# A change to a kernel

A Trainium2 kernel in raw Bass. Each change is traced through the code before it is run; then its result is given, and at the end why.

## The kernel

This version passes the check below. Parts that the changes do not touch are left out, as marked.

~~~python
import concourse.bass as bass
from concourse import mybir
from contextlib import ExitStack
import numpy as np
P = 128
NB, T, D = 8, 128, 512
NT = NB * T
C = D // P
HALF = 512
E, R = 8, 16
F = 1376
FC = (F + P - 1) // P
FR = F - (FC - 1) * P
FG = F // R
HQ, HK, DH = 32, 8, 128
REP = HQ // HK
PAGES, PSIZE, NPP = 64, 32, 16
L = NPP * PSIZE
KC = L // P
KEYS = L + T
NGP = HK // 2
UNITS = 2 * NB
EPS = 1e-6
SCALE = 1.0 / float(np.sqrt(DH))
NEG = -1e30
TWO_PI = 2.0 * np.pi
ROUND = 1.5 * 2.0 ** 23
# ... lines 28 to 30 left out
K_ID, K_BM, K_IO, K_E, K_FR, K_P, K_END = 0, 128, 136, 648, 656, 720, 721
# ... lines 32 to 41 left out
ALU = mybir.AluOpType
ACT = mybir.ActivationFunctionType
AX = mybir.AxisListType
def build(nc, a, out):
    with ExitStack() as ctx:
        def sb(name, shape, dt=fp32):
            return ctx.enter_context(nc.sbuf_tensor(name, shape, dt))
# ... lines 49 to 52 left out
        ident_r = sb("ident_r", [P, P], fp32r)
        x_scratch = nc.dram_tensor("x_scratch", (NB, P, 2, C, T), fp32, kind="Internal").ap()
        tab_scratch = nc.dram_tensor("tab_scratch", (NB, P, 4, DH), fp32, kind="Internal").ap()
        banks = ctx.enter_context(nc.psum_tensor("banks", [P, 8, 512], fp32))
        with ExitStack() as early:
            def early_sb(name, shape):
                return early.enter_context(nc.sbuf_tensor(name, shape, fp32))
# ... lines 60 to 65 left out
def layers012(nc, a, const, xT_b, acc, ints, q_w, k_w, banks):
    ident = const[:, K_ID:K_BM]
    blockmask = const[:, K_BM:K_IO]
    def bank(n):
        return banks[:, n, :]
    with ExitStack() as part1:
        ctx = part1
        def sb(name, shape, dt=fp32, stack=ctx):
            return stack.enter_context(nc.sbuf_tensor(name, shape, dt))
        def sem(name):
            return ctx.enter_context(nc.semaphore(name))
        xT_a = acc[:, :, :].rearrange("p b d -> p (b d)").rearrange("p (c t) -> p c t", c=C)
        RAW = 8
# ... lines 79 to 130 left out
        def rows(src, n, m=P):
            return src[n * P:n * P + m, :]
        def blockwise(dst, n, m=P):
            return dst[:, :, n * P:n * P + m]
# ... lines 135 to 154 left out
        def fr(n):
            return P if n < FC - 1 else FR
# ... lines 157 to 209 left out
        AD_TAIL = [g for g, (k, n) in enumerate(groups) if k == "ad" and 4 * n + 4 > FC - 1][0]
        GATHERED = 16 * (6 * NB + 2 * NB)
        block = ctx.enter_context(nc.Block())
        @block.sync
        def _(sp):
            sp.dma_start(const[:, :], a["shape_constants"]).then_inc(consts_in, 16)
            for k, g in sorted(ring_groups.items()):
                if k >= RAW:
                    prev = ring_groups[k - RAW]
                    sp.wait_ge(tr_filled[prev % 2], prev // 2 + 1)
                dst, src = load_of(g)
                sp.dma_start(dst, src).then_inc(raw_in[k % RAW], 16)
# ... lines 222 to 232 left out
                def row(name):
                    return a[name][0][bass.ds(k, 1)].rearrange("o r d -> (o r) d")
# ... lines 235 to 273 left out
            def all_copied(g):
                pe.wait_ge(tr_evac[0], (g + 1) // 2)
                pe.wait_ge(tr_evac[1], g // 2)
# ... lines 277 to 356 left out
        def _(act):
            for g in range(0, END0, 2):
                copy_out(act, g)
            act.wait_ge(router_d, 1)
            nc.scalar.activation(rt[:, 0, :, 1], rt[:, 0, :, 0], ACT.Exp).then_inc(router_exp, 1)
            act.wait_ge(gateT_filled, 1)
            nc.scalar.mul(xT_b[:, 0, 0:HALF], bank(5), 2.0)
            nc.scalar.mul(xT_b[:, 0, HALF:], bank(6), 2.0).then_inc(gateT_evac, 1)
            for g in range(END0 + END0 % 2, END1, 2):
                copy_out(act, g)
            for n in range(2 * FC):
                m = fr(n % FC)
                act.wait_ge(gu_filled, n + 1)
                if n >= 2:
                    act.wait_ge(gu_evac, n - 1)
                nc.scalar.activation(silu[0:m, n % 2, :], bank(2 + 2 * (n % 2))[0:m, :], ACT.Silu).then_inc(silu_done, 1)
# ... lines 373 to 384 left out
            def per_tile(col):
                return col.to_broadcast([P, NB, E])
# ... lines 387 to 414 left out
            def block_of(x, k):
                return x[:, k % C, (k // C % 2) * HALF:(k // C % 2 + 1) * HALF]
            def residual(k, dst, src):
                dve.wait_ge(lin_filled, k + 1)
                nc.vector.tensor_tensor(block_of(dst, k), bank(6 + k % 2), block_of(src, k), ALU.add).then_inc(lin_evac, 1)
# ... lines 420 to 457 left out
def attention_setup(nc, const, xT, ints, q_w, k_w, banks, acc, lens, ident_r, x_scratch, tab_scratch):
    ident = const[:, K_ID:K_BM]
    def bank(n):
        return banks[:, n, :]
    with ExitStack() as ctx:
        def sb(name, shape, dt=fp32):
            return ctx.enter_context(nc.sbuf_tensor(name, shape, dt))
        def sem(name):
            return ctx.enter_context(nc.semaphore(name))
# ... lines 467 to 476 left out
        def _(sp):
            sp.wait_ge(split_ready, 1)
            for b in range(NB):
                sp.dma_start(x_scratch[b], xs[:, :, :, b * T:(b + 1) * T].bitcast(fp32)).then_inc(stored, 16)
            sp.wait_ge(tabs_ready, 2)
            sp.dma_start(tab_scratch.rearrange("b p k d -> p b k d"), tabs[:, :, :, :]).then_inc(stored, 16)
            sp.wait_ge(stored, 16 * (NB + 1))
        @block.tensor
        def _(pe):
            for t in range(NB):
                for c in range(C):
                    last = pe.transpose(bank(t)[:, c * P:(c + 1) * P], xT[:, c, t * T:(t + 1) * T], ident)
                last.then_inc(x_filled, 1)
        @block.scalar
        def _(act):
            nc.scalar.copy(xs[:, 0, :, :], xT[:, :, :]).then_inc(hi_ready, 1)
            act.wait_ge(ang_ready, 1)
            nc.scalar.activation(ang[:, 0:2, :], ang[:, 0:2, :], ACT.Sin).then_inc(sin_ready, 1)
            for t in range(NB):
                act.wait_ge(x_filled, t + 1)
                nc.scalar.copy(acc[:, t, :], bank(t)).then_inc(x_evac, 1)
# ... lines 498 to 500 left out
            def link(ins):
                n[0] += 1
                ins.then_inc(step, 1)
                dve.wait_ge(step, n[0])
# ... lines 505 to 528 left out
            def rows_of(x, lo):
                return x[:, lo:lo + h].rearrange("p (o i) -> p o i", o=1).to_broadcast([P, NB, h])
# ... lines 531 to 536 left out
def attention(nc, a, out, const, banks, acc, lens, ident_r, x_scratch, tab_scratch):
    ident = const[:, K_ID:K_BM]
    key_index = const[:, K_IO:K_E]
    def bank(n):
        return banks[:, n, :]
    QP, OUT, SNEW = bank(0), bank(2), bank(5)
    flat01 = banks[:, 0:2, :].rearrange("p n c -> p (n c)")
    QK5 = flat01[:, 0:5 * DH].rearrange("p (h d) -> p h d", h=5)
    KV = bank(1)[:, 0:2 * DH]
    VN = bank(1)[:, DH:2 * DH]
    KTN = bank(1)[:, 2 * DH:4 * DH].rearrange("p (k t) -> p k t", k=2)
    KTC = bank(6)
    QTH, QTL = bank(7), bank(0)
    P_HI, P_LO = (bank(6), bank(0)), (bank(7), bank(1))
    with ExitStack() as ctx:
        def sb(name, shape, dt=fp32):
            return ctx.enter_context(nc.sbuf_tensor(name, shape, dt))
        RING = 4
# ... lines 555 to 560 left out
        tab = sb("tab", [P, 4, DH])
# ... lines 562 to 564 left out
        mask = sb("mask", [P, L])
        unused = sb("unused", [P, REP])
        ss = sb("ss", [P, 3, 5])
        idle = sb("idle", [P, 1])
        half_power = sb("half_power", [P, 5])
        qn = sb("qn", [P, 5, DH])
        rope_a = sb("rope_a", [P, 5, DH])
        rope_b = sb("rope_b", [P, 5, DH])
        sq = rope_b
        qr = sb("qr", [P, 2, 5, DH], fp32r)
        qT = [sb(f"qT{s}", [P, 2, REP, T], fp32r) for s in range(2)]
        kT = [sb(f"kT{s}", [P, 2, KEYS], fp32r) for s in range(2)]
        v_new = [sb(f"v_new{s}", [P, DH]) for s in range(2)]
        v = [sb(f"v{s}", [P, 2, KC + 1, DH], fp32r) for s in range(2)]
        probs = sb("probs", [P, REP, KEYS])
        p_hi = sb("p_hi", [P, REP, KEYS], fp32r)
        p_lo = sb("p_lo", [P, REP, KEYS], fp32r)
        stat = sb("stat", [P, 3, REP])
        sums = sb("sums", [P, 4, REP])
        pT = [sb(f"pT{s}", [P, 2, REP * T], fp32r) for s in range(2)]
        oT = sb("oT", [P, 2, REP * T], fp32r)
        count = {}
        def sem(name, n=0):
            s = ctx.enter_context(nc.semaphore(name))
            if n:
                count[s.name] = n
            return s
# ... lines 592 to 597 left out
        squared = sem("squared", 1)
        summed, ms_ready = sem("summed", 1), sem("ms_ready", 1)
        inv_rms = sem("inv_rms", 1)
        qn_ready = sem("qn_ready", 1)
        crossed = sem("crossed", 1)
        rotated, qr_hi = sem("rotated", 1), sem("qr_hi", 1)
        roped = sem("roped", 1)
        v_hi, v_ready = sem("v_hi", 1), sem("v_ready", 1)
        ktc_filled, ktc_hi, ktc_evac = sem("ktc_filled", 1), sem("ktc_hi", 1), sem("ktc_evac", 1)
        qt_filled, qt_evac = sem("qt_filled", 1), sem("qt_evac", 1)
        snew_filled = sem("snew_filled", 1)
        s_filled = sem("s_filled", REP)
        newmax = sem("newmax", 2)
        masked = sem("masked", REP)
        exp_done = sem("exp_done", REP)
        total, inverse = sem("total", 1), sem("inverse", 1)
        p_hi_ready, p_split = sem("p_hi_ready", REP), sem("p_split", REP)
        pt_filled = sem("pt_filled", KC + 1)
        p_hi_evac, p_lo_evac = sem("p_hi_evac", KC + 1), sem("p_lo_evac", KC + 1)
        pv_done = sem("pv_done", KC + 1)
        o_hi, o_ready = sem("o_hi", 1), sem("o_ready", 1)
        out_filled, out_evac = sem("out_filled", 1), sem("out_evac", 1)
        def wait(eng, s, u, n=None):
            k = count[s.name]
            eng.wait_ge(s, (u + 2) * k + (k if n is None else n))
        def before_first(eng, sems):
            for s in sems:
                eng.sem_inc(s, 2 * count[s.name])
        def row_count(u, n):
            return (u + 2) * (n // 2)
        def loops(eng, prepare, front, unit, tail):
            with eng.Fori(0, NGP) as g:
                prepare(g)
                u0 = g * UNITS
                front(u0, 0)
                unit(u0, 0, 0, False, True)
                with eng.Fori(0, NB - 1) as b:
                    u = u0 + 2 * b
                    unit(u + 1, 1, b, True, True)
                    unit(u + 2, 0, b + 1, True, True)
                unit(u0 + UNITS - 1, 1, NB - 1, True, False)
                tail(u0 + UNITS - 1, 1, NB - 1)
        def pt_slot_free(eng, u, c):
            if c < 2:
                wait(eng, pv_done, u - 1)
            else:
                wait(eng, pv_done, u, c - 1)
        def flat(x):
            return x.rearrange("p h t -> p (h t)")
        block = ctx.enter_context(nc.Block())
        @block.sync
        def _(sp):
            sp.dma_start(pages[:, :], a["itok_Bx16_0_63"].rearrange("(o b) n -> o (b n)", o=1)).then_inc(pages_in, 16)
            sp.wait_ge(pages_in, 16)
            wq = a["L3_cond_Wq"].rearrange("(g n p) d -> g n p d", g=NGP, p=P)
            wk = a["L3_cond_Wk"].rearrange("(g n p) d -> g n p d", g=NGP, p=P)
            wv = a["L3_cond_Wv"].rearrange("(g n p) d -> g n p d", g=NGP, p=P)
            wo = a["L3_cond_Wo"].rearrange("(o p) (g j k) -> g o j p k", p=P, g=NGP, j=2)
            cache = {"k": a["L3_cond_k_cache"], "v": a["L3_cond_v_cache"]}
            with sp.Fori(0, NGP) as g:
                for n in range(20):
                    if n < 8:
                        src = wq[bass.ds(g, 1), n]
                    elif n < 12:
                        src = (wk if n < 10 else wv)[bass.ds(g, 1), n % 2]
                    else:
                        src = wo[bass.ds(g, 1), (n - 12) // 2, n % 2]
                    sp.wait_ge(wt_filled, g * 20 + n + 1)
                    sp.dma_start(w_raw[:, n % RING, :], src.rearrange("o p d -> (o p) d")).then_inc(w_in[n % RING], 16)
                with sp.Fori(0, NB) as b:
                    u = g * UNITS + 2 * b
                    row_pages = [sp.value_load(pages[0:1, bass.ds(b * NPP + n, 1)], min_val=0, max_val=PAGES - 1) for n in range(NPP)]
                    def gather(dst, kind, s):
                        for n in range(NPP):
                            sp.dma_start(dst[PSIZE * (n % 4):PSIZE * (n % 4 + 1), n // 4, :, :],
                                         cache[kind][bass.ds(row_pages[n], 1), :, bass.ds(2 * g, 2), :].rearrange("o s h d -> (o s) h d")).then_inc(s, 16)
                    wait(sp, proj_filled, u - 1)
                    sp.dma_start(xb[:, :, :, :].bitcast(fp32), x_scratch[bass.ds(b, 1)].rearrange("o p k c t -> (o p) k c t")).then_inc(row_in, 16)
                    wait(sp, qr_hi, u - 1)
                    sp.dma_start(tab[:, :, :], tab_scratch[bass.ds(b, 1)].rearrange("o p k d -> (o p) k d")).then_inc(row_in, 16)
                    wait(sp, ktc_filled, u - 1)
                    gather(k_raw, "k", k_in)
                    wait(sp, masked, u - 1)
                    sp.dma_start(len_b[:, :], lens[:, bass.ds(b, 1)]).then_inc(len_in, 16)
                    wait(sp, v_ready, u - 1)
                    gather(v_raw, "v", v_in)
            wait(sp, out_evac, NGP * UNITS - 1)
            sp.dma_start(out.rearrange("b t d -> t b d"), acc[:, :, :]).then_inc(out_stored, 16)
            sp.wait_ge(out_stored, 16)
        @block.tensor
        def _(pe):
            before_first(pe, [proj_filled, ktc_filled, qt_filled, snew_filled, s_filled, pt_filled, pv_done, out_filled])
            pe.sem_inc(wt_filled, RING)
            def product(dst, w, x, start, stop):
                pe.matmul(dst, w[0], x[0], start=start, stop=False)
                pe.matmul(dst, w[0], x[1], start=False, stop=False)
                return pe.matmul(dst, w[1], x[0], start=False, stop=stop)
            def halves(x, *at):
                return x[(slice(None), 0) + at], x[(slice(None), 1) + at]
            def turn(dst, src, identity=ident_r[:, :]):
                return pe.transpose(dst.bitcast(fp32r), src, identity)
            def prepare(g):
                for n in range(20):
                    pe.wait_ge(w_in[n % RING], (g * 5 + n // RING + 1) * 16)
                    if n < 2:
                        wait(pe, (p_hi_evac, p_lo_evac)[n], g * UNITS - 1)
                    else:
                        pe.wait_ge(wt_lo, g * 20 + n - 1)
                    for c in range(C):
                        last = pe.transpose(bank(6 + n % 2)[:, c * P:(c + 1) * P], w_raw[:, n % RING, c * P:(c + 1) * P], ident)
                    last.then_inc(wt_filled, 1)
                pe.wait_ge(wt_lo, (g + 1) * 20)
            def project(u, j):
                if j == 0:
                    pe.wait_ge(row_in, row_count(u, 32))
                wait(pe, qt_evac, u - 1)
                for c in range(C):
                    product(QP, halves(xb, c), halves(wqT, c, slice(j * REP * DH, (j + 1) * REP * DH)), c == 0, c == C - 1)
                for c in range(C):
                    last = product(KV, halves(xb, c), halves(wkvT, c, j), c == 0, c == C - 1)
                last.then_inc(proj_filled, 1)
            def cached_keys(u, j):
                if j == 0:
                    pe.wait_ge(k_in, row_count(u, 16 * NPP))
                for c in range(KC):
                    last = pe.transpose(KTC[:, c * P:(c + 1) * P], k_raw[:, c, j, :], ident)
                last.then_inc(ktc_filled, 1)
            def queries(u):
                wait(pe, roped, u)
                for h in range(REP):
                    turn(QTH[:, h * T:(h + 1) * T], qr[:, 0, h, :])
                for h in range(REP):
                    turn(QTL[:, h * T:(h + 1) * T], qr[:, 1, h, :])
                for k in range(2):
                    last = turn(KTN[:, k, :], qr[:, k, REP, :])
                last.then_inc(qt_filled, 1)
            def scores(u, s):
                q, k = qT[s], kT[s]
                wait(pe, qt_evac, u)
                wait(pe, ktc_evac, u)
                wait(pe, exp_done, u - 1)
                for h in range(REP):
                    last = product(SNEW[:, h * T:(h + 1) * T], halves(q, h), halves(k, slice(L, KEYS)), True, True)
                last.then_inc(snew_filled, 1)
                for h in range(REP):
                    if h < 2:
                        wait(pe, masked, u - 1, h + 3)
                    else:
                        wait(pe, masked, u, h - 1)
                    product(bank(3 + h % 2), halves(q, h), halves(k, slice(0, L)), True, True).then_inc(s_filled, 1)
            def values(u, j, c):
                wait(pe, p_hi_evac, u, c + 1)
                wait(pe, p_lo_evac, u, c + 1)
                product(OUT, halves(v[j], c), halves(pT[c % 2]), c == 0, c == KC).then_inc(pv_done, 1)
            def attend(u, j, follow):
                wait(pe, p_split, u)
                wait(pe, v_ready, u)
                wait(pe, out_evac, u - 1)
                for c in range(KC + 1):
                    if c == 1 and follow:
                        wait(pe, qn_ready, u + 2)
                    if c >= 2:
                        wait(pe, p_hi_evac, u, c - 1)
                        wait(pe, p_lo_evac, u, c - 1)
                    for half, dst in ((p_hi, P_HI), (p_lo, P_LO)):
                        for h in range(REP):
                            last = turn(dst[c % 2][:, h * T:(h + 1) * T], half[:, h, c * P:(c + 1) * P])
                    last.then_inc(pt_filled, 1)
                    if c >= 1:
                        values(u, j, c - 1)
                values(u, j, KC)
            def project_out(u, j):
                wait(pe, o_ready, u)
                for h in range(REP):
                    last = product(OUT, halves(oT, slice(h * T, (h + 1) * T)), halves(woT, j * REP + h), h == 0, h == REP - 1)
                last.then_inc(out_filled, 1)
            def front(u, j):
                project(u, j)
                cached_keys(u, j)
                queries(u)
            def tail(u, j, b):
                attend(u, j, False)
                project_out(u, j)
            def unit(u, j, b, attend_last, follow):
                if follow:
                    project(u + 1, 1 - j)
                scores(u, j)
                if attend_last:
                    attend(u - 1, 1 - j, follow)
                if follow:
                    cached_keys(u + 1, 1 - j)
                    queries(u + 1)
                if attend_last:
                    project_out(u - 1, 1 - j)
            loops(pe, prepare, front, unit, tail)
        @block.scalar
        def _(act):
            before_first(act, [squared, v_hi, ktc_hi, qt_evac, exp_done, p_hi_ready, p_hi_evac, o_hi])
            def prepare(g):
                for n in range(20):
                    act.wait_ge(wt_filled, g * 20 + n + 1 + RING)
                    nc.scalar.copy(place_of_weights(n, wqT, wkvT, woT)[:, 0], bank(6 + n % 2).rearrange("p (c t) -> p c t", c=C)).then_inc(wt_hi, 1)
            def squares(u, j):
                wait(act, proj_filled, u)
                wait(act, v_ready, u - 2)
                nc.scalar.copy(v_new[j][:, :], VN)
                wait(act, rotated, u - 1)
                nc.scalar.activation(sq[:, :, :], QK5, ACT.Square).then_inc(squared, 1)
            def cached_keys(u, j):
                wait(act, ktc_filled, u)
                wait(act, s_filled, u - 2)
                nc.scalar.copy(kT[j][:, 0, 0:L], KTC).then_inc(ktc_hi, 1)
            def queries(u, j):
                wait(act, qt_filled, u)
                nc.scalar.copy(flat(qT[j][:, 0, :, :]), QTH)
                nc.scalar.copy(flat(qT[j][:, 1, :, :]), QTL)
                nc.scalar.copy(kT[j][:, :, L:KEYS], KTN).then_inc(qt_evac, 1)
            def scale_probs(u, heads):
                wait(act, inverse, u)
                wait(act, pt_filled, u - 1)
                for h in heads:
                    nc.scalar.activation(p_hi[:, h, :], probs[:, h, :], ACT.Copy, scale=sums[:, 3, h:h + 1]).then_inc(p_hi_ready, 1)
            def split_values(u, j):
                if j == 0:
                    act.wait_ge(v_in, row_count(u, 16 * NPP))
                wait(act, pv_done, u - 2)
                wait(act, v_ready, u - 2)
                nc.scalar.copy(v[j][:, 0, 0:KC, :], v_raw[:, :, j, :])
                nc.scalar.copy(v[j][:, 0, KC, :], v_new[j][:, :]).then_inc(v_hi, 1)
            def exps(u, h):
                wait(act, masked, u, h + 1)
                nc.scalar.activation(probs[:, h, 0:L], probs[:, h, 0:L], ACT.Exp, bias=stat[:, 2, h:h + 1], scale=-1.0,
                                     accum_out=sums[:, 0, h:h + 1])
                nc.scalar.activation(probs[:, h, L:KEYS], SNEW[:, h * T:(h + 1) * T], ACT.Exp, bias=stat[:, 2, h:h + 1], scale=SCALE,
                                     accum_out=sums[:, 1, h:h + 1]).then_inc(exp_done, 1)
            def probs_out(u, c):
                wait(act, pt_filled, u, c + 1)
                pt_slot_free(act, u, c)
                nc.scalar.copy(pT[c % 2][:, 0, :], P_HI[c % 2]).then_inc(p_hi_evac, 1)
            def output(u):
                wait(act, pv_done, u)
                wait(act, out_filled, u - 1)
                nc.scalar.copy(oT[:, 0, :], OUT).then_inc(o_hi, 1)
            def front(u, j):
                squares(u, j)
                cached_keys(u, j)
                queries(u, j)
            def tail(u, j, b):
                for c in range(KC + 1):
                    probs_out(u, c)
                output(u)
            def unit(u, j, b, attend_last, follow):
                if follow:
                    squares(u + 1, 1 - j)
                exps(u, 0)
                exps(u, 1)
                for c in range(KC + 1):
                    if attend_last:
                        probs_out(u - 1, c)
                    if c < 2:
                        exps(u, 2 + c)
                if attend_last:
                    output(u - 1)
                if follow:
                    cached_keys(u + 1, 1 - j)
                scale_probs(u, (0, 1))
                if follow:
                    queries(u + 1, 1 - j)
                scale_probs(u, (2, 3))
                split_values(u, j)
            loops(act, prepare, front, unit, tail)
        @block.gpsimd
        def _(pool):
            before_first(pool, [inv_rms, crossed, rotated, qr_hi, roped, v_ready])
            pool.memset(half_power[:, :], -0.5).then_inc(power_set, 1)
            pool.wait_ge(power_set, 1)
            def carry_wait():
                nc.gpsimd.tensor_tensor(idle[:, :], half_power[:, 0:1], half_power[:, 0:1], ALU.add)
            def front(u, j):
                if j == 0:
                    pool.wait_ge(row_in, row_count(u, 32))
                wait(pool, ms_ready, u)
                wait(pool, qn_ready, u - 1)
                nc.gpsimd.tensor_tensor(ss[:, 2, :], ss[:, 1, :], half_power[:, :], ALU.pow).then_inc(inv_rms, 1)
                wait(pool, qn_ready, u)
                h = DH // 2
                nc.gpsimd.tensor_tensor(rope_a[:, 0:REP, :], qn[:, 0:REP, :], tab[:, 0:1, :].to_broadcast([P, REP, DH]), ALU.mult)
                nc.gpsimd.tensor_tensor(rope_a[:, REP, :], qn[:, REP, :], tab[:, 1, :], ALU.mult)
                for lo, of in ((0, h), (h, 0)):
                    nc.gpsimd.tensor_tensor(rope_b[:, 0:REP, lo:lo + h], qn[:, 0:REP, of:of + h], tab[:, 2:3, lo:lo + h].to_broadcast([P, REP, h]), ALU.mult)
                    last = nc.gpsimd.tensor_tensor(rope_b[:, REP, lo:lo + h], qn[:, REP, of:of + h], tab[:, 3, lo:lo + h], ALU.mult)
                last.then_inc(crossed, 1)
                wait(pool, crossed, u)
                nc.gpsimd.tensor_tensor(rope_a[:, :, :], rope_a[:, :, :], rope_b[:, :, :], ALU.add).then_inc(rotated, 1)
                wait(pool, rotated, u)
                wait(pool, qt_filled, u - 1)
                carry_wait()
                nc.gpsimd.tensor_copy(qr[:, 0, :, :], rope_a[:, :, :]).then_inc(qr_hi, 1)
                wait(pool, qr_hi, u)
                nc.gpsimd.tensor_tensor(qr[:, 1, :, :], rope_a[:, :, :], qr[:, 0, :, :].bitcast(fp32), ALU.subtract).then_inc(roped, 1)
            def split_values(u, j):
                wait(pool, v_hi, u)
                nc.gpsimd.tensor_tensor(v[j][:, 1, 0:KC, :], v_raw[:, :, j, :], v[j][:, 0, 0:KC, :].bitcast(fp32), ALU.subtract)
                nc.gpsimd.tensor_tensor(v[j][:, 1, KC, :], v_new[j][:, :], v[j][:, 0, KC, :].bitcast(fp32), ALU.subtract).then_inc(v_ready, 1)
            def nothing(*_):
                pass
            def unit(u, j, b, attend_last, follow):
                if follow:
                    front(u + 1, 1 - j)
                split_values(u, j)
            loops(pool, nothing, front, unit, nothing)
        @block.vector
        def _(dve):
            before_first(dve, [summed, ms_ready, qn_ready, ktc_evac, newmax, masked, total, inverse,
                               p_split, p_lo_evac, o_ready, out_evac])
            def prepare(g):
                for n in range(20):
                    dve.wait_ge(wt_hi, g * 20 + n + 1)
                    w = place_of_weights(n, wqT, wkvT, woT)
                    nc.vector.tensor_tensor(w[:, 1], bank(6 + n % 2).rearrange("p (c t) -> p c t", c=C), w[:, 0].bitcast(fp32), ALU.subtract).then_inc(wt_lo, 1)
            def mean_squares(u):
                wait(dve, squared, u)
                nc.vector.tensor_reduce(ss[:, 0, :], sq[:, :, :], AX.X, ALU.add).then_inc(summed, 1)
                wait(dve, summed, u)
                wait(dve, inv_rms, u - 1)
                nc.vector.tensor_scalar(ss[:, 1, :], ss[:, 0, :], 1.0 / DH, EPS, ALU.mult, ALU.add).then_inc(ms_ready, 1)
            def normed(u):
                wait(dve, inv_rms, u)
                wait(dve, rotated, u - 1)
                nc.vector.tensor_tensor(qn[:, :, :], QK5, ss[:, 2, :].rearrange("p (h o) -> p h o", o=1).to_broadcast([P, 5, DH]), ALU.mult).then_inc(qn_ready, 1)
            def new_maxima(u, s):
                if s == 0:
                    dve.wait_ge(len_in, row_count(u, 16))
                    nc.vector.tensor_scalar(mask[:, :], key_index, len_b[:, 0:1], NEG, ALU.is_ge, ALU.mult).then_inc(mask_ready, 1)
                    dve.wait_ge(mask_ready, (u + 2) // 2)
                wait(dve, snew_filled, u)
                wait(dve, exp_done, u - 1)
                nc.vector.tensor_reduce(stat[:, 0, :], SNEW.rearrange("p (h k) -> p h k", h=REP), AX.X, ALU.max).then_inc(newmax, 1)
                wait(dve, newmax, u, 1)
                nc.vector.tensor_scalar(stat[:, 1, :], stat[:, 0, :], -SCALE, None, ALU.mult).then_inc(newmax, 1)
                wait(dve, newmax, u, 2)
            def maxima(u, h):
                wait(dve, p_split, u - 1, h + 1)
                wait(dve, s_filled, u, h + 1)
                nc.vector.memset(unused[:, h:h + 1], 0.0)
                nc.vector.tensor_tensor_reduce(out=probs[:, h, 0:L], in0=bank(3 + h % 2), in1=mask[:, :], scale=-SCALE,
                                               scalar=stat[:, 1, h:h + 1], op0=ALU.add, op1=ALU.min,
                                               accum_out=stat[:, 2, h:h + 1]).then_inc(masked, 1)
            def inverse_sums(u):
                wait(dve, exp_done, u)
                nc.vector.tensor_tensor(sums[:, 2, :], sums[:, 0, :], sums[:, 1, :], ALU.add).then_inc(total, 1)
                wait(dve, total, u)
                nc.vector.reciprocal(sums[:, 3, :], sums[:, 2, :]).then_inc(inverse, 1)
            def split_probs(u, heads):
                for h in heads:
                    wait(dve, p_hi_ready, u, h + 1)
                    nc.vector.scalar_tensor_tensor(p_lo[:, h, :], probs[:, h, :], sums[:, 3, h:h + 1], p_hi[:, h, :].bitcast(fp32),
                                                   ALU.mult, ALU.subtract).then_inc(p_split, 1)
            def probs_out(u, c):
                wait(dve, pt_filled, u, c + 1)
                pt_slot_free(dve, u, c)
                nc.vector.tensor_copy(pT[c % 2][:, 1, :], P_LO[c % 2]).then_inc(p_lo_evac, 1)
            def output(u):
                wait(dve, o_hi, u)
                nc.vector.tensor_tensor(oT[:, 1, :], OUT, oT[:, 0, :].bitcast(fp32), ALU.subtract).then_inc(o_ready, 1)
            def add_out(u, b):
                wait(dve, out_filled, u)
                wait(dve, out_evac, u - 1)
                o = acc[:, bass.ds(b, 1), :].rearrange("p o d -> p (o d)")
                nc.vector.tensor_tensor(o, OUT, o, ALU.add).then_inc(out_evac, 1)
            def cached_keys(u, s):
                wait(dve, ktc_hi, u)
                nc.vector.tensor_tensor(kT[s][:, 1, 0:L], KTC, kT[s][:, 0, 0:L].bitcast(fp32), ALU.subtract).then_inc(ktc_evac, 1)
            def front(u, j):
                mean_squares(u)
                normed(u)
                cached_keys(u, j)
            def tail(u, j, b):
                for c in range(KC + 1):
                    probs_out(u, c)
                output(u)
                add_out(u, b)
            def unit(u, j, b, attend_last, follow):
                if follow:
                    mean_squares(u + 1)
                new_maxima(u, j)
                maxima(u, 0)
                if follow:
                    normed(u + 1)
                for h in range(1, REP):
                    maxima(u, h)
                if attend_last:
                    for c in range(KC + 1):
                        probs_out(u - 1, c)
                    output(u - 1)
                inverse_sums(u)
                if follow:
                    cached_keys(u + 1, 1 - j)
                split_probs(u, (0, 1))
                if attend_last:
                    add_out(u - 1, b if j == 1 else b - 1)
                split_probs(u, (2, 3))
            loops(dve, prepare, front, unit, tail)
_INS = ['x', 'itok_B_0_7', 'itok_B_2_6', 'itok_B_0_23', 'itok_Bx16_0_63', 'itok_B_207_1644', 'L0_cond_W', 'L0_cond_Wr', 'L0_cond_A',
        'L0_cond_B', 'L1_cond_W_gate', 'L1_cond_W_up', 'L1_cond_W_down', 'L1_cond_A_gate', 'L1_cond_B_gate', 'L1_cond_A_up',
# ... lines 1003 to 1005 left out
def kernel(**inputs):
# ... lines 1007 to 1014 left out
    for name, x in given.items():
        arrays[f"in_{name}"] = x
        args[name] = nc.dram_tensor(f"in_{name}", x.shape, _mybir.dt.from_np(x.dtype), kind="ExternalInput").ap()
    out = nc.dram_tensor("out_0", (NB, T, D), _mybir.dt.float32, kind="ExternalOutput").ap()
# ... lines 1019 to 1022 left out
~~~

## The check

Each version is built for the chip and then run in the instruction-level simulator with its race detector on. The run must end, and the outputs must be finite and agree with the reference within bounds. A version can fail by a data race, a semaphore race, a deadlock, NaN or inf, wrong values, a read of memory that it has not written, or a refusal by the build. The simulator fills memory that was never written with NaN and refuses most reads of bytes that still belong to an earlier tile.

## Change 1, to the kernel above

~~~diff
--- before.py
+++ after.py
@@ -544,10 +544,9 @@
     QK5 = flat01[:, 0:5 * DH].rearrange("p (h d) -> p h d", h=5)
     KV = bank(1)[:, 0:2 * DH]
     VN = bank(1)[:, DH:2 * DH]
-    KTN = bank(1)[:, 2 * DH:4 * DH].rearrange("p (k t) -> p k t", k=2)
-    KTC = bank(6)
-    QTH, QTL = bank(7), bank(0)
-    P_HI, P_LO = (bank(6), bank(0)), (bank(7), bank(1))
+    KTN = bank(1)[:, 2 * DH:2 * DH + T]
+    QT, KTC = bank(6), bank(7)
+    PT = (bank(6), bank(7))
     with ExitStack() as ctx:
         def sb(name, shape, dt=fp32):
             return ctx.enter_context(nc.sbuf_tensor(name, shape, dt))
@@ -565,20 +564,16 @@
         mask = sb("mask", [P, L])
         unused = sb("unused", [P, REP])
         ss = sb("ss", [P, 3, 5])
-        idle = sb("idle", [P, 1])
         half_power = sb("half_power", [P, 5])
         qn = sb("qn", [P, 5, DH])
-        rope_a = sb("rope_a", [P, 5, DH])
+        qr = sb("qr", [P, 5, DH])
         rope_b = sb("rope_b", [P, 5, DH])
         sq = rope_b
-        qr = sb("qr", [P, 2, 5, DH], fp32r)
         qT = [sb(f"qT{s}", [P, 2, REP, T], fp32r) for s in range(2)]
         kT = [sb(f"kT{s}", [P, 2, KEYS], fp32r) for s in range(2)]
         v_new = [sb(f"v_new{s}", [P, DH]) for s in range(2)]
         v = [sb(f"v{s}", [P, 2, KC + 1, DH], fp32r) for s in range(2)]
-        probs = sb("probs", [P, REP, KEYS])
-        p_hi = sb("p_hi", [P, REP, KEYS], fp32r)
-        p_lo = sb("p_lo", [P, REP, KEYS], fp32r)
+        probs = [sb(f"probs{s}", [P, REP, KEYS]) for s in range(2)]
         stat = sb("stat", [P, 3, REP])
         sums = sb("sums", [P, 4, REP])
         pT = [sb(f"pT{s}", [P, 2, REP * T], fp32r) for s in range(2)]
@@ -600,18 +595,17 @@
         inv_rms = sem("inv_rms", 1)
         qn_ready = sem("qn_ready", 1)
         crossed = sem("crossed", 1)
-        rotated, qr_hi = sem("rotated", 1), sem("qr_hi", 1)
-        roped = sem("roped", 1)
+        rotated = sem("rotated", 1)
         v_hi, v_ready = sem("v_hi", 1), sem("v_ready", 1)
         ktc_filled, ktc_hi, ktc_evac = sem("ktc_filled", 1), sem("ktc_hi", 1), sem("ktc_evac", 1)
-        qt_filled, qt_evac = sem("qt_filled", 1), sem("qt_evac", 1)
+        qt_filled, qt_hi, qt_evac = sem("qt_filled", 1), sem("qt_hi", 1), sem("qt_evac", 1)
         snew_filled = sem("snew_filled", 1)
         s_filled = sem("s_filled", REP)
         newmax = sem("newmax", 2)
         masked = sem("masked", REP)
         exp_done = sem("exp_done", REP)
         total, inverse = sem("total", 1), sem("inverse", 1)
-        p_hi_ready, p_split = sem("p_hi_ready", REP), sem("p_split", REP)
+        scaled = sem("scaled", REP)
         pt_filled = sem("pt_filled", KC + 1)
         p_hi_evac, p_lo_evac = sem("p_hi_evac", KC + 1), sem("p_lo_evac", KC + 1)
         pv_done = sem("pv_done", KC + 1)
@@ -673,7 +667,7 @@
                                          cache[kind][bass.ds(row_pages[n], 1), :, bass.ds(2 * g, 2), :].rearrange("o s h d -> (o s) h d")).then_inc(s, 16)
                     wait(sp, proj_filled, u - 1)
                     sp.dma_start(xb[:, :, :, :].bitcast(fp32), x_scratch[bass.ds(b, 1)].rearrange("o p k c t -> (o p) k c t")).then_inc(row_in, 16)
-                    wait(sp, qr_hi, u - 1)
+                    wait(sp, crossed, u - 1)
                     sp.dma_start(tab[:, :, :], tab_scratch[bass.ds(b, 1)].rearrange("o p k d -> (o p) k d")).then_inc(row_in, 16)
                     wait(sp, ktc_filled, u - 1)
                     gather(k_raw, "k", k_in)
@@ -694,14 +688,10 @@
                 return pe.matmul(dst, w[1], x[0], start=False, stop=stop)
             def halves(x, *at):
                 return x[(slice(None), 0) + at], x[(slice(None), 1) + at]
-            def turn(dst, src, identity=ident_r[:, :]):
-                return pe.transpose(dst.bitcast(fp32r), src, identity)
             def prepare(g):
                 for n in range(20):
                     pe.wait_ge(w_in[n % RING], (g * 5 + n // RING + 1) * 16)
-                    if n < 2:
-                        wait(pe, (p_hi_evac, p_lo_evac)[n], g * UNITS - 1)
-                    else:
+                    if n >= 2:
                         pe.wait_ge(wt_lo, g * 20 + n - 1)
                     for c in range(C):
                         last = pe.transpose(bank(6 + n % 2)[:, c * P:(c + 1) * P], w_raw[:, n % RING, c * P:(c + 1) * P], ident)
@@ -710,7 +700,7 @@
             def project(u, j):
                 if j == 0:
                     pe.wait_ge(row_in, row_count(u, 32))
-                wait(pe, qt_evac, u - 1)
+                wait(pe, qn_ready, u - 1)
                 for c in range(C):
                     product(QP, halves(xb, c), halves(wqT, c, slice(j * REP * DH, (j + 1) * REP * DH)), c == 0, c == C - 1)
                 for c in range(C):
@@ -723,49 +713,38 @@
                     last = pe.transpose(KTC[:, c * P:(c + 1) * P], k_raw[:, c, j, :], ident)
                 last.then_inc(ktc_filled, 1)
             def queries(u):
-                wait(pe, roped, u)
+                wait(pe, rotated, u)
+                wait(pe, qt_evac, u - 1)
                 for h in range(REP):
-                    turn(QTH[:, h * T:(h + 1) * T], qr[:, 0, h, :])
-                for h in range(REP):
-                    turn(QTL[:, h * T:(h + 1) * T], qr[:, 1, h, :])
-                for k in range(2):
-                    last = turn(KTN[:, k, :], qr[:, k, REP, :])
-                last.then_inc(qt_filled, 1)
-            def scores(u, s):
-                q, k = qT[s], kT[s]
+                    pe.transpose(QT[:, h * T:(h + 1) * T], qr[:, h, :], ident)
+                pe.transpose(KTN, qr[:, REP, :], ident).then_inc(qt_filled, 1)
+            def new_scores(u, s):
                 wait(pe, qt_evac, u)
-                wait(pe, ktc_evac, u)
                 wait(pe, exp_done, u - 1)
                 for h in range(REP):
-                    last = product(SNEW[:, h * T:(h + 1) * T], halves(q, h), halves(k, slice(L, KEYS)), True, True)
+                    last = product(SNEW[:, h * T:(h + 1) * T], halves(qT[s], h), halves(kT[s], slice(L, KEYS)), True, True)
                 last.then_inc(snew_filled, 1)
+            def scores(u, s, h):
+                wait(pe, ktc_evac, u)
+                if h < 2:
+                    wait(pe, masked, u - 1, h + 3)
+                else:
+                    wait(pe, masked, u, h - 1)
+                product(bank(3 + h % 2), halves(qT[s], h), halves(kT[s], slice(0, L)), True, True).then_inc(s_filled, 1)
+            def turn_probs(u, j, c):
+                if c == 0:
+                    wait(pe, scaled, u)
+                if c >= 2:
+                    wait(pe, p_lo_evac, u, c - 1)
                 for h in range(REP):
-                    if h < 2:
-                        wait(pe, masked, u - 1, h + 3)
-                    else:
-                        wait(pe, masked, u, h - 1)
-                    product(bank(3 + h % 2), halves(q, h), halves(k, slice(0, L)), True, True).then_inc(s_filled, 1)
+                    last = pe.transpose(PT[c % 2][:, h * T:(h + 1) * T], probs[j][:, h, c * P:(c + 1) * P], ident)
+                last.then_inc(pt_filled, 1)
             def values(u, j, c):
-                wait(pe, p_hi_evac, u, c + 1)
+                if c == 0:
+                    wait(pe, v_ready, u)
+                    wait(pe, out_evac, u - 1)
                 wait(pe, p_lo_evac, u, c + 1)
                 product(OUT, halves(v[j], c), halves(pT[c % 2]), c == 0, c == KC).then_inc(pv_done, 1)
-            def attend(u, j, follow):
-                wait(pe, p_split, u)
-                wait(pe, v_ready, u)
-                wait(pe, out_evac, u - 1)
-                for c in range(KC + 1):
-                    if c == 1 and follow:
-                        wait(pe, qn_ready, u + 2)
-                    if c >= 2:
-                        wait(pe, p_hi_evac, u, c - 1)
-                        wait(pe, p_lo_evac, u, c - 1)
-                    for half, dst in ((p_hi, P_HI), (p_lo, P_LO)):
-                        for h in range(REP):
-                            last = turn(dst[c % 2][:, h * T:(h + 1) * T], half[:, h, c * P:(c + 1) * P])
-                    last.then_inc(pt_filled, 1)
-                    if c >= 1:
-                        values(u, j, c - 1)
-                values(u, j, KC)
             def project_out(u, j):
                 wait(pe, o_ready, u)
                 for h in range(REP):
@@ -776,14 +755,27 @@
                 cached_keys(u, j)
                 queries(u)
             def tail(u, j, b):
-                attend(u, j, False)
+                for c in range(KC + 1):
+                    turn_probs(u, j, c)
+                    if c >= 1:
+                        values(u, j, c - 1)
+                values(u, j, KC)
                 project_out(u, j)
             def unit(u, j, b, attend_last, follow):
                 if follow:
                     project(u + 1, 1 - j)
-                scores(u, j)
+                new_scores(u, j)
+                scores(u, j, 0)
+                scores(u, j, 1)
+                for c in range(KC + 1):
+                    if attend_last:
+                        turn_probs(u - 1, 1 - j, c)
+                    if c < 2:
+                        scores(u, j, 2 + c)
+                    if c >= 1 and attend_last:
+                        values(u - 1, 1 - j, c - 1)
                 if attend_last:
-                    attend(u - 1, 1 - j, follow)
+                    values(u - 1, 1 - j, KC)
                 if follow:
                     cached_keys(u + 1, 1 - j)
                     queries(u + 1)
@@ -792,7 +784,7 @@
             loops(pe, prepare, front, unit, tail)
         @block.scalar
         def _(act):
-            before_first(act, [squared, v_hi, ktc_hi, qt_evac, exp_done, p_hi_ready, p_hi_evac, o_hi])
+            before_first(act, [squared, v_hi, ktc_hi, qt_hi, exp_done, p_hi_evac, o_hi])
             def prepare(g):
                 for n in range(20):
                     act.wait_ge(wt_filled, g * 20 + n + 1 + RING)
@@ -809,14 +801,8 @@
                 nc.scalar.copy(kT[j][:, 0, 0:L], KTC).then_inc(ktc_hi, 1)
             def queries(u, j):
                 wait(act, qt_filled, u)
-                nc.scalar.copy(flat(qT[j][:, 0, :, :]), QTH)
-                nc.scalar.copy(flat(qT[j][:, 1, :, :]), QTL)
-                nc.scalar.copy(kT[j][:, :, L:KEYS], KTN).then_inc(qt_evac, 1)
-            def scale_probs(u, heads):
-                wait(act, inverse, u)
-                wait(act, pt_filled, u - 1)
-                for h in heads:
-                    nc.scalar.activation(p_hi[:, h, :], probs[:, h, :], ACT.Copy, scale=sums[:, 3, h:h + 1]).then_inc(p_hi_ready, 1)
+                nc.scalar.copy(kT[j][:, 0, L:KEYS], KTN)
+                nc.scalar.copy(flat(qT[j][:, 0, :, :]), QT).then_inc(qt_hi, 1)
             def split_values(u, j):
                 if j == 0:
                     act.wait_ge(v_in, row_count(u, 16 * NPP))
@@ -824,16 +810,16 @@
                 wait(act, v_ready, u - 2)
                 nc.scalar.copy(v[j][:, 0, 0:KC, :], v_raw[:, :, j, :])
                 nc.scalar.copy(v[j][:, 0, KC, :], v_new[j][:, :]).then_inc(v_hi, 1)
-            def exps(u, h):
+            def exps(u, h, s):
                 wait(act, masked, u, h + 1)
-                nc.scalar.activation(probs[:, h, 0:L], probs[:, h, 0:L], ACT.Exp, bias=stat[:, 2, h:h + 1], scale=-1.0,
+                nc.scalar.activation(probs[s][:, h, 0:L], probs[s][:, h, 0:L], ACT.Exp, bias=stat[:, 2, h:h + 1], scale=-1.0,
                                      accum_out=sums[:, 0, h:h + 1])
-                nc.scalar.activation(probs[:, h, L:KEYS], SNEW[:, h * T:(h + 1) * T], ACT.Exp, bias=stat[:, 2, h:h + 1], scale=SCALE,
+                nc.scalar.activation(probs[s][:, h, L:KEYS], SNEW[:, h * T:(h + 1) * T], ACT.Exp, bias=stat[:, 2, h:h + 1], scale=SCALE,
                                      accum_out=sums[:, 1, h:h + 1]).then_inc(exp_done, 1)
             def probs_out(u, c):
                 wait(act, pt_filled, u, c + 1)
                 pt_slot_free(act, u, c)
-                nc.scalar.copy(pT[c % 2][:, 0, :], P_HI[c % 2]).then_inc(p_hi_evac, 1)
+                nc.scalar.copy(pT[c % 2][:, 0, :], PT[c % 2]).then_inc(p_hi_evac, 1)
             def output(u):
                 wait(act, pv_done, u)
                 wait(act, out_filled, u - 1)
@@ -849,30 +835,26 @@
             def unit(u, j, b, attend_last, follow):
                 if follow:
                     squares(u + 1, 1 - j)
-                exps(u, 0)
-                exps(u, 1)
+                exps(u, 0, j)
+                exps(u, 1, j)
                 for c in range(KC + 1):
                     if attend_last:
                         probs_out(u - 1, c)
                     if c < 2:
-                        exps(u, 2 + c)
+                        exps(u, 2 + c, j)
+                if follow:
+                    cached_keys(u + 1, 1 - j)
                 if attend_last:
                     output(u - 1)
                 if follow:
-                    cached_keys(u + 1, 1 - j)
-                scale_probs(u, (0, 1))
-                if follow:
                     queries(u + 1, 1 - j)
-                scale_probs(u, (2, 3))
                 split_values(u, j)
             loops(act, prepare, front, unit, tail)
         @block.gpsimd
         def _(pool):
-            before_first(pool, [inv_rms, crossed, rotated, qr_hi, roped, v_ready])
+            before_first(pool, [inv_rms, crossed, rotated, v_ready])
             pool.memset(half_power[:, :], -0.5).then_inc(power_set, 1)
             pool.wait_ge(power_set, 1)
-            def carry_wait():
-                nc.gpsimd.tensor_tensor(idle[:, :], half_power[:, 0:1], half_power[:, 0:1], ALU.add)
             def front(u, j):
                 if j == 0:
                     pool.wait_ge(row_in, row_count(u, 32))
@@ -880,21 +862,16 @@
                 wait(pool, qn_ready, u - 1)
                 nc.gpsimd.tensor_tensor(ss[:, 2, :], ss[:, 1, :], half_power[:, :], ALU.pow).then_inc(inv_rms, 1)
                 wait(pool, qn_ready, u)
+                wait(pool, qt_filled, u - 1)
                 h = DH // 2
-                nc.gpsimd.tensor_tensor(rope_a[:, 0:REP, :], qn[:, 0:REP, :], tab[:, 0:1, :].to_broadcast([P, REP, DH]), ALU.mult)
-                nc.gpsimd.tensor_tensor(rope_a[:, REP, :], qn[:, REP, :], tab[:, 1, :], ALU.mult)
+                nc.gpsimd.tensor_tensor(qr[:, 0:REP, :], qn[:, 0:REP, :], tab[:, 0:1, :].to_broadcast([P, REP, DH]), ALU.mult)
+                nc.gpsimd.tensor_tensor(qr[:, REP, :], qn[:, REP, :], tab[:, 1, :], ALU.mult)
                 for lo, of in ((0, h), (h, 0)):
                     nc.gpsimd.tensor_tensor(rope_b[:, 0:REP, lo:lo + h], qn[:, 0:REP, of:of + h], tab[:, 2:3, lo:lo + h].to_broadcast([P, REP, h]), ALU.mult)
                     last = nc.gpsimd.tensor_tensor(rope_b[:, REP, lo:lo + h], qn[:, REP, of:of + h], tab[:, 3, lo:lo + h], ALU.mult)
                 last.then_inc(crossed, 1)
                 wait(pool, crossed, u)
-                nc.gpsimd.tensor_tensor(rope_a[:, :, :], rope_a[:, :, :], rope_b[:, :, :], ALU.add).then_inc(rotated, 1)
-                wait(pool, rotated, u)
-                wait(pool, qt_filled, u - 1)
-                carry_wait()
-                nc.gpsimd.tensor_copy(qr[:, 0, :, :], rope_a[:, :, :]).then_inc(qr_hi, 1)
-                wait(pool, qr_hi, u)
-                nc.gpsimd.tensor_tensor(qr[:, 1, :, :], rope_a[:, :, :], qr[:, 0, :, :].bitcast(fp32), ALU.subtract).then_inc(roped, 1)
+                nc.gpsimd.tensor_tensor(qr[:, :, :], qr[:, :, :], rope_b[:, :, :], ALU.add).then_inc(rotated, 1)
             def split_values(u, j):
                 wait(pool, v_hi, u)
                 nc.gpsimd.tensor_tensor(v[j][:, 1, 0:KC, :], v_raw[:, :, j, :], v[j][:, 0, 0:KC, :].bitcast(fp32), ALU.subtract)
@@ -909,7 +886,7 @@
         @block.vector
         def _(dve):
             before_first(dve, [summed, ms_ready, qn_ready, ktc_evac, newmax, masked, total, inverse,
-                               p_split, p_lo_evac, o_ready, out_evac])
+                               scaled, p_lo_evac, qt_evac, o_ready, out_evac])
             def prepare(g):
                 for n in range(20):
                     dve.wait_ge(wt_hi, g * 20 + n + 1)
@@ -936,11 +913,11 @@
                 wait(dve, newmax, u, 1)
                 nc.vector.tensor_scalar(stat[:, 1, :], stat[:, 0, :], -SCALE, None, ALU.mult).then_inc(newmax, 1)
                 wait(dve, newmax, u, 2)
-            def maxima(u, h):
-                wait(dve, p_split, u - 1, h + 1)
+            def maxima(u, h, s):
+                wait(dve, pt_filled, u - 2)
                 wait(dve, s_filled, u, h + 1)
                 nc.vector.memset(unused[:, h:h + 1], 0.0)
-                nc.vector.tensor_tensor_reduce(out=probs[:, h, 0:L], in0=bank(3 + h % 2), in1=mask[:, :], scale=-SCALE,
+                nc.vector.tensor_tensor_reduce(out=probs[s][:, h, 0:L], in0=bank(3 + h % 2), in1=mask[:, :], scale=-SCALE,
                                                scalar=stat[:, 1, h:h + 1], op0=ALU.add, op1=ALU.min,
                                                accum_out=stat[:, 2, h:h + 1]).then_inc(masked, 1)
             def inverse_sums(u):
@@ -948,15 +925,17 @@
                 nc.vector.tensor_tensor(sums[:, 2, :], sums[:, 0, :], sums[:, 1, :], ALU.add).then_inc(total, 1)
                 wait(dve, total, u)
                 nc.vector.reciprocal(sums[:, 3, :], sums[:, 2, :]).then_inc(inverse, 1)
-            def split_probs(u, heads):
+            def scale_probs(u, heads, s):
+                wait(dve, inverse, u)
                 for h in heads:
-                    wait(dve, p_hi_ready, u, h + 1)
-                    nc.vector.scalar_tensor_tensor(p_lo[:, h, :], probs[:, h, :], sums[:, 3, h:h + 1], p_hi[:, h, :].bitcast(fp32),
-                                                   ALU.mult, ALU.subtract).then_inc(p_split, 1)
+                    nc.vector.tensor_scalar(probs[s][:, h, :], probs[s][:, h, :], sums[:, 3, h:h + 1], None, ALU.mult).then_inc(scaled, 1)
             def probs_out(u, c):
-                wait(dve, pt_filled, u, c + 1)
-                pt_slot_free(dve, u, c)
-                nc.vector.tensor_copy(pT[c % 2][:, 1, :], P_LO[c % 2]).then_inc(p_lo_evac, 1)
+                wait(dve, p_hi_evac, u, c + 1)
+                nc.vector.tensor_tensor(pT[c % 2][:, 1, :], PT[c % 2], pT[c % 2][:, 0, :].bitcast(fp32), ALU.subtract).then_inc(p_lo_evac, 1)
+            def queries(u, s):
+                wait(dve, qt_hi, u)
+                nc.vector.tensor_tensor(kT[s][:, 1, L:KEYS], KTN, kT[s][:, 0, L:KEYS].bitcast(fp32), ALU.subtract)
+                nc.vector.tensor_tensor(flat(qT[s][:, 1, :, :]), QT, flat(qT[s][:, 0, :, :]).bitcast(fp32), ALU.subtract).then_inc(qt_evac, 1)
             def output(u):
                 wait(dve, o_hi, u)
                 nc.vector.tensor_tensor(oT[:, 1, :], OUT, oT[:, 0, :].bitcast(fp32), ALU.subtract).then_inc(o_ready, 1)
@@ -972,6 +951,7 @@
                 mean_squares(u)
                 normed(u)
                 cached_keys(u, j)
+                queries(u, j)
             def tail(u, j, b):
                 for c in range(KC + 1):
                     probs_out(u, c)
@@ -981,22 +961,27 @@
                 if follow:
                     mean_squares(u + 1)
                 new_maxima(u, j)
-                maxima(u, 0)
+                maxima(u, 0, j)
                 if follow:
                     normed(u + 1)
-                for h in range(1, REP):
-                    maxima(u, h)
-                if attend_last:
-                    for c in range(KC + 1):
+                maxima(u, 1, j)
+                for c in range(KC + 1):
+                    if attend_last:
                         probs_out(u - 1, c)
-                    output(u - 1)
-                inverse_sums(u)
+                    if c < 2:
+                        maxima(u, 2 + c, j)
+                    if c == 3:
+                        inverse_sums(u)
+                        scale_probs(u, (0, 1), j)
                 if follow:
                     cached_keys(u + 1, 1 - j)
-                split_probs(u, (0, 1))
+                if attend_last:
+                    output(u - 1)
+                if follow:
+                    queries(u + 1, 1 - j)
+                scale_probs(u, (2, 3), j)
                 if attend_last:
                     add_out(u - 1, b if j == 1 else b - 1)
-                split_probs(u, (2, 3))
             loops(dve, prepare, front, unit, tail)
 _INS = ['x', 'itok_B_0_7', 'itok_B_2_6', 'itok_B_0_23', 'itok_Bx16_0_63', 'itok_B_207_1644', 'L0_cond_W', 'L0_cond_Wr', 'L0_cond_A',
         'L0_cond_B', 'L1_cond_W_gate', 'L1_cond_W_up', 'L1_cond_W_down', 'L1_cond_A_gate', 'L1_cond_B_gate', 'L1_cond_A_up',
~~~

### Trace

1. The hunks, in diff order.
 - Views: KTN becomes one 128-column block of bank 1 (columns 256:384). QT is bank 6, KTC bank 7, PT banks 6 and 7.
 - Buffers: idle, rope_a, p_hi, p_lo are removed, qr is plain fp32 `[P, 5, DH]`, probs has two slots.
 - Semaphores: qr_hi, roped, p_hi_ready, p_split go; qt_hi and scaled (count 4) come.
 - Sync: the tab load waits `crossed`.
 - PE: `prepare` loses its n < 2 waits, `project` waits `qn_ready` instead of `qt_evac`, queries and probs are turned in fp32, scores and turns interleave.
 - ACT: scale_probs leaves; queries copies only the high halves.
 - Pool: builds qr in place.
 - DVE: gains scale_probs and queries; probs_out becomes a subtract.

2. Space and operands. One extra probs slot costs 4 * 640 * 4 = 10,240 bytes per partition, while p_hi and p_lo free 20,480, so use shrinks. Every new DVE subtract has one PSUM input (QT, KTN or PT) and one SBUF input, within the one-PSUM-input limit of the Trainium skill's PSUM page. Pool touches only qr, qn, tab, rope_b, all SBUF. All start at partition 0. Transposes take fp32 sources, `ident` and fp32 banks. Legal.

3. Semaphore starts. qt_evac moves to the DVE `before_first` list with its producer. qt_hi is in the ACT list, scaled in the DVE list. For u = 0, `maxima` waits pt_filled for u-2 = -2: 0*5 + 5 = 5, met by the initial 10. Project(0) waits qn_ready for -1: 1 + 1 = 2, met by the initial 2. Each has one producing engine.

4. Does `prepare` for g = 1 overwrite bank 6 or 7 under a reader? The preceding tail ends in `project_out`, which waits `o_ready`. DVE issues that after five probs_out, and values(KC) itself waited p_lo_evac 5. ACT reads of PT precede each p_lo_evac through p_hi_evac. The removed waits are covered.

5. Banks 6 and 7 inside a unit. turn_probs c=0 writes bank 6, where QT of u lived; new_scores waited qt_evac of u. c=1 writes bank 7, where KTC lived; scores waited ktc_evac of u. c=2..4 wait p_lo_evac of c-1, so both readers are done. cached_keys(u+1) and queries(u+1) follow values(u-1, KC), which waited p_lo_evac 5. In the first unit, with no attend, queries waits qt_evac of u and scores waited ktc_evac. Ordered on all trips.

6. probs slots. maxima(u) writes slot u % 2 after pt_filled of u-2, the last reader. ACT writes columns L:KEYS after masked, so it inherits that order. scale_probs waits inverse, which waits all four exp_done. PE reads after scaled 4. pT: DVE dropped pt_slot_free but waits p_hi_evac, which ACT issues after that same test. Written, read and reused in order.

7. Pool and tab. qr is rewritten after qt_filled of u-1, the PE read. The in-place add waits crossed. A Pool core takes its share of each instruction in turn, so completion of the last rope_b product on all cores means the tab reads are over; the sync wait on `crossed` suffices. Dropping carry_wait loses no data.

8. Deadlock, middle trip. PE scores 0 and 1 come before the c loop, so DVE maxima 0 and 1 release scores 2 (masked 1) and 3 (masked 2). ACT exps 2 and 3 sit after probs_out 0 and 1, whose turns PE issues at c=0 and c=1. DVE inverse_sums at c=3 needs exp_done 4, which ACT reaches after its c=1. ACT cached_keys waits ktc_filled, which PE posts after values(KC), needing p_lo_evac 5 from DVE c=4. Queries, output and project_out then follow in compatible orders. No cycle appears; with follow False the same calls merely drop out.

9. kT and qT. ACT overwrites slot u % 2 after s_filled of u-2, by which PE has also finished the earlier SNEW products. PE reads after qt_evac, posted after both DVE subtracts, themselves after qt_hi. Complete.

10. Bank 1. Who guards KTN when project(u+1) runs? project writes QP in bank 0, then KV into bank 1, columns 0:256, after `wait(pe, qn_ready, u - 1)`; called with u+1, that means qn_ready of u. KTN of u lies in columns 256:384 of the same bank. It is read by ACT `nc.scalar.copy(kT[j][:, 0, L:KEYS], KTN)` and by the DVE subtract ending in qt_evac of u. qn_ready of u precedes rotated of u, hence precedes even the write of KTN, so it cannot cover those reads.

11. Is another wait between them? First trip: front(0) ends PE with queries(0); unit(0) starts with project(1), j=1, no row_in wait, and qn_ready of 0 is already in. new_scores waits qt_evac of 0 only after project. Middle trip: queries(u), then project_out(u-1), which waits o_ready of u-1. DVE issues output(u-1) before queries(u), and ACT issues output(u-1) before its queries(u), so o_ready comes too early. row_in for j=0 depends on proj_filled, which is earlier still. Nothing orders the KV matmuls after the KTN reads. The removed qt_evac wait was what did.

12. Bytes are disjoint, 0:256 against 256:384, so values stay right in a plain byte model. The Trainium skill's PSUM page, however, states that a TensorE write and a ScalarE or VectorE read of one bank and quadrant collide whichever columns they use, and that guarding is by bank. Twelve QP matmuls stand before KV, so ACT and DVE will often be done in time; that is timing, not a wait. Bank 0 is safe: its only readers, squares and normed, end before qn_ready.

13. Weighing. No byte-level hazard, cycle or numeric fault was found. The remaining fault is the unordered bank 1 pair: KV matmuls of u+1 against KTN reads of u, present from the first unit. The forecast is a data race of the bank-conflict kind, with doubt as to whether disjoint columns with a timing margin are reported.

Verdict before the run: it fails with a data race (chance of passing: 37 in 100).

### Result

The version failed with a data race.

~~~text
PsumBankConflict: PSUM bank conflict (core 0): Activation READ(banks) and the earlier PE WRITE(banks) both use PSUM bank 1, partitions 0-31, and nothing orders them: the earlier instruction is PE instruction #916 and engine Activation is only synchronized with PE instructions through #898.
Prior Instruction I-2847 :  PE Matmult out=[dt.float32@banks_set+512:[[4096, 128], [1, 256]]] in=[dt.float32r@wkvT_set+768:[[4096, 128], [1, 256]], dt.float32r@xb_set+640:[[1024, 128], [1, 128]]] start_tensor_calc=False stop_tensor_calc=False tile_size=(128, 128) tile_position=(0, 0) 
Current Instruction I-3561 : ACT TensorCopy wait:S[qt_filled]>=R[Activation_tmp_3542] out=[dt.float32r@kT0_set+512:[[1280, 128], [1, 128]]] in=[dt.float32@banks_set+768:[[4096, 128], [1, 128]]] 
~~~

## Trying a fix

Steps 10 to 12 found this fault. PE #916, at `banks_set+512`, is a KV matmul of `project(1, 1)` in bank 1; the ACT copy into `kT0_set+512` reads KTN at `banks_set+768`. ACT knows PE only through #898. Only KV writes bank 1 there, so its guard belongs just before KV: `qt_evac` of `u - 1`.

~~~diff
--- before.py
+++ after.py
@@ -704,4 +704,5 @@
                 for c in range(C):
                     product(QP, halves(xb, c), halves(wqT, c, slice(j * REP * DH, (j + 1) * REP * DH)), c == 0, c == C - 1)
+                wait(pe, qt_evac, u - 1)
                 for c in range(C):
                     last = product(KV, halves(xb, c), halves(wkvT, c, j), c == 0, c == C - 1)
~~~

`qt_evac` follows the DVE read of KTN and, through `qt_hi`, the ACT read, so both precede KV. DVE posts it in the preceding unit or front from PE work already issued, and `new_scores` waits for the same count next, so no cycle arises. For u = 0 the count is 2, met by the initial 2. QP keeps its `qn_ready` wait. Rechecking banks 2 to 7, the probs slots and sums showed no second fault; one in the reordered units remains the risk. Chance of passing: 88 in 100.

The patched version passed the check.

The run confirms that the added wait closes the reported pair; the patched version was not run on a chip. It cures the fault, giving up only overlap of the KV matmuls with the preceding unit's query and key evacuation. The same wait in `queries` is now redundant. "`project(1, 1)`" guesses at left-out shapes. "`new_scores` waits for the same count next" is false in `front`, where its count is one higher. "In the preceding unit or front" also misses one case: for the `front` of a later `g`, the awaited `qt_evac` is posted in the last unit but one, since the last unit runs with `follow` False.

## Why change 1 failed

The rule comes from the message and from the Trainium skill's PSUM page: guard by bank and quadrant, not by address. Before the change, `wait(pe, qt_evac, u - 1)` at the head of `project` held both matmul groups behind the reads of KTN. By that page, accesses that overlap in time on a chip raise an error, and the reader mostly gets wrong data. Not run on a chip.

The trace in hindsight. The forecast was right. Step 10 decided it, with step 12 supplying the bank rule.

Step 11 is false in "queries(u), then project_out(u-1), which waits o_ready of u-1" and in "output(u-1) before queries(u)". Queries(u) sits in unit(u-1), beside output(u-2) and project_out(u-2). Output(u-1) comes in unit(u), after queries(u). With u-2 the conclusion stands. Step 2's "Pool touches only qr, qn, tab, rope_b" leaves out operands such as ss, half_power and v, which are SBUF too, so its conclusion also stands. Step 11's row_in remark is incomplete: the tab load also waits `crossed` of u, still earlier than KTN.

The result settles step 13's doubt: disjoint columns of one bank are reported. Step 12's "often be done in time" was a guess. The patched version's pass agrees with steps 5 to 9, which found the other orders sound. No deciding step rested on left-out lines.

To carry over. When a wait before a matmul is exchanged for an earlier one, list every tile in each PSUM bank and quadrant that matmul writes, other columns included. Check that the new wait, or another one that still stands before the matmul, comes after each earlier ScalarE and VectorE read or write of them.
